# A change to a kernel

A Trainium2 kernel in raw Bass. Each change is traced through the code before it is run; then its result is given, and at the end why.

## The inputs

From the reference program:

~~~python
kernel_name = 'mk_xattn_seq_d1_seqx_r2_da25b8'
~~~

The reference program's inputs, by name, type and shape:

~~~text
x: float32 [4, 2048, 512]
ctx_1024: float32 [4, 77, 512]
mask_BxSxS2_bk1: bool [4, 2048, 77]
L0_xattn_wq: float32 [512, 512]
L0_xattn_wk: float32 [512, 512]
L0_xattn_wv: float32 [512, 512]
L0_xattn_wo: float32 [512, 512]
L0_xattn_gamma: float32 [512]
L0_xattn_beta: float32 [512]
~~~

## The kernel

This version passes the check below.

~~~python
import numpy as np
import concourse.bass as bass
from concourse import mybir
from contextlib import ExitStack
P = 128
NB, LQ, D, H, HD, LK = 4, 2048, 512, 16, 32, 77
KT = D // P
T = NB * LQ // P
NBLK = T // 4
TB = LQ // P
GW = 4 * LK
NG = 4
HH = H // 2
U = T // 2
SCALE = float(np.float32(1.0) / np.sqrt(np.float32(HD)))
EPS = 1e-5
MASKED = -3.0e38
XR = 2
NX = 4
YS = 2
def cross_attention_layernorm(nc, x, xT, ctxT, mask, wq, wk, wv, wo, gamma, beta, out):
    f32, f32r, bf16, u8 = mybir.dt.float32, mybir.dt.float32r, mybir.dt.bfloat16, mybir.dt.uint8
    ALU = mybir.AluOpType
    ACT = mybir.ActivationFunctionType
    AX = mybir.AxisListType
    x_v = x.rearrange("(t p) d -> t p d", p=P)
    out_v = out.rearrange("(t p) d -> t p d", p=P)
    def w_v(w):
        return w.rearrange("(k p) n -> p k n", p=P)
    ctx = ExitStack()
    with ctx:
        def sb(name, shape, dt=f32):
            return ctx.enter_context(nc.sbuf_tensor(name, shape, dt))
        def sem(name):
            return ctx.enter_context(nc.semaphore(name))
        wqh = sb("wqh", [P, KT, D], f32r)
        wql = sb("wql", [P, KT, D], f32r)
        woh = sb("woh", [P, KT, D], f32r)
        wol = sb("wol", [P, KT, D], f32r)
        kh = sb("kh", [P, NG, NB, GW], f32r)
        kl = sb("kl", [P, NG, NB, GW], f32r)
        vs = sb("vs", [LK, NB, D])
        msk = sb("msk", [P, 2, TB * LK], u8)
        mb = sb("mb", [P, 2, TB, LK], bf16)
        poison = sb("poison", [P, T])
        pf = sb("pf", [P, 2, TB])
        gam = sb("gam", [P, D])
        bet = sb("bet", [P, D])
        ident = sb("ident", [P, P])
        mhalf = sb("mhalf", [P, 1])
        xraw = sb("xraw", [P, NX, D])
        xh = sb("xh", [P, 2, KT, D], f32r)
        xl = sb("xl", [P, 2, KT, D], f32r)
        pr = sb("pr", [P, 2, H, LK])
        nm = sb("nm", [P, 2, H])
        sm = sb("sm", [P, 2, H])
        rec = sb("rec", [P, 2, H])
        ptr = sb("ptr", [LK, H, 2 * P])
        ah = sb("ah", [P, NG, 2 * P], f32r)
        al = sb("al", [P, NG, 2 * P], f32r)
        xres = sb("xres", [P, XR, D])
        st = sb("st", [P, 2, 6])
        mv = sb("mv", [P, 2, 2])
        rs = sb("rs", [P, 2, 3])
        ql0 = sb("ql0", [P, NG, D], f32r)
        with ExitStack() as start:
            def early(name, shape):
                return start.enter_context(nc.sbuf_tensor(name, shape, f32))
            wk_sb = early("wk_sb", [P, KT, D])
            wraw = early("wraw", [P, KT, D])
            wv_sb = early("wv_sb", [P, KT, D])
            ctx_sb = early("ctx_sb", [P, KT, NB * LK])
        qh0 = sb("qh0", [P, NG, D], f32r)
        qh1 = sb("qh1", [P, NG, D], f32r)
        ql1 = sb("ql1", [P, NG, D], f32r)
        z = sb("z", [P, 2, D])
        y = sb("y", [P, YS, D])
        qh, ql = (qh0, qh1), (ql0, ql1)
        bank = [ctx.enter_context(nc.psum_tensor(f"bank{i}", [P, 512], f32)) for i in range(8)]
        SB, PTB, AVB, MB = bank[0:2], bank[2:4], bank[4:6], bank[6:8]
        d_k = [sem(f"d_k{k}") for k in range(KT)]
        d_wv, d_wq, d_wo = (sem(n) for n in ("d_wv", "d_wq", "d_wo"))
        d_msk, d_gb = [sem(f"d_msk{i}") for i in range(2)], sem("d_gb")
        d_xt = [sem(f"d_xt{i}") for i in range(NX)]
        d_xr = [sem(f"d_xr{i}") for i in range(XR)]
        d_y = [sem(f"d_y{i}") for i in range(YS)]
        p_k, p_v, p_q, p_s, p_tp, p_pv, p_o = (
            sem(n) for n in ("p_k", "p_v", "p_q", "p_s", "p_tp", "p_pv", "p_o"))
        a_w, a_k, a_v, a_xh, a_qh, a_pt, a_exp, a_ah = (
            sem(n) for n in ("a_w", "a_k", "a_v", "a_xh", "a_qh", "a_pt", "a_exp", "a_ah"))
        v_z, v_w, v_k, v_mb, v_pf, v_ps, v_ql, v_st, v_max, v_sum, v_rec, v_norm, v_al, v_res, v_bs, v_bn, v_y = (
            sem(n) for n in ("v_z", "v_w", "v_k", "v_mb", "v_pf", "v_ps", "v_ql", "v_st", "v_max", "v_sum", "v_rec",
                             "v_norm", "v_al", "v_res", "v_bs", "v_bn", "v_y"))
        g_z, g_id, g_xl, g_c, g_ap, g_y = (
            sem(n) for n in ("g_z", "g_id", "g_xl", "g_c", "g_ap", "g_y"))
        def rstd_count(t):
            return 5 * min(t, T - 2) + 3 * max(t - T + 2, 0) + 3
        misc = [("q", i) for i in range(4)]
        for t in range(T + 3):
            misc += [("q", t + 4)] if t + 4 < T else []
            misc += [("o", t - 3)] if t >= 3 else []
        place = {use: n for n, use in enumerate(misc)}
        def misc_bank(use):
            return MB[place[use] % 2]
        def misc_free(pe, use):
            n = place[use] - 2
            if n < 0:
                return
            kind, i = misc[n]
            reader = {"q": v_ql, "o": v_res}[kind]
            pe.wait_ge(reader, i + 1)
        block = ctx.enter_context(nc.Block())
        @block.sync
        def _(sp):
            for k in range(KT):
                sp.dma_start(ctx_sb[:, k, :], ctxT[:, k, :]).then_inc(d_k[k], 16)
                sp.dma_start(wk_sb[:, k, :], w_v(wk)[:, k, :]).then_inc(d_k[k], 16)
            def load_slice(n):
                if n >= NX:
                    sp.wait_ge(g_xl, n - NX + 1)
                sp.dma_start(xraw[:, n % NX, :], xT[n // KT, :, n % KT, :]).then_inc(d_xt[n % NX], 16)
            def load_res(t):
                if t >= XR:
                    sp.wait_ge(v_res, t - XR + 1)
                sp.dma_start(xres[:, t % XR], x_v[t]).then_inc(d_xr[t % XR], 16)
            for n in range(4):
                load_slice(n)
            sp.dma_start(wraw[:], w_v(wq)).then_inc(d_wq, 16)
            sp.dma_start(wv_sb[:], w_v(wv)).then_inc(d_wv, 16)
            def load_mask(b):
                if b >= 2:
                    sp.wait_ge(v_ps, b - 1)
                sp.dma_start(msk[:, b % 2], mask[:, b * TB * LK:(b + 1) * TB * LK]).then_inc(d_msk[b % 2], 16)
            load_mask(0)
            for n in range(4, 8):
                load_slice(n)
            sp.wait_ge(v_w, 1)
            sp.dma_start(wraw[:], w_v(wo)).then_inc(d_wo, 16)
            for t in range(XR):
                load_res(t)
            sp.dma_start(gam[:], gamma.partition_broadcast(P)).then_inc(d_gb, 16)
            sp.dma_start(bet[:], beta.partition_broadcast(P)).then_inc(d_gb, 16)
            load_mask(1)
            for n in range(8, 11):
                load_slice(n)
            for t in range(T + 4):
                if t + 11 < 4 * NBLK:
                    load_slice(t + 11)
                if t in (TB, 2 * TB):
                    load_mask(t // TB + 1)
                if t >= 4:
                    o = t - 4
                    if o + XR < T:
                        load_res(o + XR)
                    if o < T - 2:
                        sp.wait_ge(g_y, o + 1)
                    else:
                        sp.wait_ge(v_y, 3 * (o - T + 3))
                    sp.dma_start(out_v[o], y[:, o % YS]).then_inc(d_y[o % YS], 16)
            for i in range(YS):
                sp.wait_ge(d_y[i], 16 * len(range(i, T, YS)))
        @block.tensor
        def _(pe):
            for k in range(KT):
                pe.wait_ge(d_k[k], 32)
                for g in range(NG):
                    mm = nc.tensor.matmul(bank[g][:, 0:NB * LK], wk_sb[:, k, g * P:(g + 1) * P], ctx_sb[:, k, :],
                                          start=(k == 0), stop=(k == KT - 1))
                    if k == KT - 1:
                        mm.then_inc(p_k, 1)
            def project_v(b):
                for k in range(KT):
                    last = nc.tensor.matmul(AVB[b % 2][0:LK, :], ctx_sb[:, k, b * LK:(b + 1) * LK], wv_sb[:, k, :],
                                            start=(k == 0), stop=(k == KT - 1))
                last.then_inc(p_v, 1)
            def project_q(i):
                blk, m = i // 4, i % 4
                misc_free(pe, ("q", i))
                pe.wait_ge(g_xl, 4 * (blk + 1))
                o = misc_bank(("q", i))
                n = 0
                for k in range(KT):
                    for w, s in ((wqh, xh), (wqh, xl), (wql, xh)):
                        last = nc.tensor.matmul(o[:], w[:, k, m * P:(m + 1) * P], s[:, blk % 2, k, :],
                                                start=(n == 0), stop=(n == 3 * KT - 1))
                        n += 1
                last.then_inc(p_q, 1)
            def scores(t, groups):
                blk, r = t // 4, t % 4
                for g in groups:
                    i = NG * t + g
                    pe.wait_ge(v_ql, 4 * blk + g + 1)
                    if i >= 2:
                        pe.wait_ge(v_st, i - 1)
                    o = SB[i % 2][:, 0:GW]
                    for n, (w, s) in enumerate(((qh, kh), (qh, kl), (ql, kh))):
                        last = nc.tensor.matmul(o, w[blk % 2][:, g, r * P:(r + 1) * P], s[:, g, t // TB, :],
                                                start=(n == 0), stop=(n == 2))
                    last.then_inc(p_s, 1)
            def transpose_p(t, half):
                pe.wait_ge(v_norm, 2 * t + half + 1)
                for G in (2 * half, 2 * half + 1):
                    i = 4 * t + G
                    if i >= 2:
                        pe.wait_ge(a_pt, i - 1)
                    for j in range(4):
                        last = nc.tensor.transpose(PTB[i % 2][0:LK, j * P:(j + 1) * P], pr[:, t % 2, 4 * G + j, :],
                                                   ident[:])
                    last.then_inc(p_tp, 1)
            def weigh_v(u):
                b = 2 * u // TB
                for p in range(2):
                    pe.wait_ge(a_pt, 8 * u + 4 + 2 * p + 2)
                    if u >= 1:
                        pe.wait_ge(v_al, 2 * (u - 1) + p + 1)
                    for g in (2 * p, 2 * p + 1):
                        for j in range(4):
                            h = 4 * g + j
                            last = nc.tensor.matmul(
                                AVB[p][HD * j:HD * (j + 1), (g % 2) * 2 * P:(g % 2 + 1) * 2 * P],
                                vs[:, b, h * HD:(h + 1) * HD], ptr[:, h, :], start=True, stop=True)
                    last.then_inc(p_pv, 1)
            def project_o(t):
                u, r = t // 2, t % 2
                misc_free(pe, ("o", t))
                o = misc_bank(("o", t))
                n = 0
                for k in range(KT):
                    if k % 2 == 0:
                        pe.wait_ge(v_al, 2 * u + k // 2 + 1)
                    for w, s in ((ah, woh), (ah, wol), (al, woh)):
                        last = nc.tensor.matmul(o[:], w[:, k, r * P:(r + 1) * P], s[:, k, :],
                                                start=(n == 0), stop=(n == 3 * KT - 1))
                        n += 1
                last.then_inc(p_o, 1)
            pe.wait_ge(a_w, 1)
            pe.wait_ge(v_w, 1)
            for i in range(4):
                project_q(i)
            pe.wait_ge(d_wv, 16)
            for b in range(NB):
                if b >= 2:
                    pe.wait_ge(a_v, b - 1)
                project_v(b)
            pe.wait_ge(v_k, 16)
            pe.wait_ge(g_id, 2)
            for t in range(T + 3):
                if t < T:
                    scores(t, (0, 1))
                if 1 <= t <= T:
                    transpose_p(t - 1, 0)
                if t + 4 < T:
                    project_q(t + 4)
                if t < T:
                    scores(t, (2, 3))
                if 1 <= t <= T:
                    transpose_p(t - 1, 1)
                if t == 3:
                    pe.wait_ge(a_w, 2)
                    pe.wait_ge(v_w, 2)
                if t >= 3:
                    project_o(t - 3)
                if 2 <= t <= T and t % 2 == 0:
                    if t == 2:
                        pe.wait_ge(a_v, NB)
                    weigh_v(t // 2 - 1)
        @block.scalar
        def _(act):
            def keep(dst, src):
                return nc.scalar.activation(dst, src, ACT.Copy)
            def keep_x(n):
                act.wait_ge(d_xt[n % NX], 16 * (n // NX + 1))
                if n // KT >= 2:
                    act.wait_ge(p_q, 4 * (n // KT - 1))
                keep(xh[:, n // KT % 2, n % KT, :], xraw[:, n % NX, :]).then_inc(a_xh, 1)
            for n in range(4):
                keep_x(n)
            act.wait_ge(v_z, 1)
            act.wait_ge(d_wq, 16)
            keep(wqh[:], wraw[:]).then_inc(a_w, 1)
            for g in range(NG):
                act.wait_ge(p_k, g + 1)
                for j in range(4):
                    rows = slice(32 * j, 32 * j + 32)
                    keep(kh[rows, g, :, j * LK:(j + 1) * LK],
                         bank[g][rows, 0:NB * LK].rearrange("p (b k) -> p b k", b=NB)).then_inc(a_k, 1)
            for n in range(4, 8):
                keep_x(n)
            def keep_q(i):
                blk, m = i // 4, i % 4
                act.wait_ge(p_q, i + 1)
                if i == 0:
                    act.wait_ge(p_k, NG)
                if i == 4:
                    act.wait_ge(v_w, 2)
                if blk >= 2:
                    act.wait_ge(p_s, 4 * NG * (blk - 1))
                keep(qh[blk % 2][:, m, :], misc_bank(("q", i))[:]).then_inc(a_qh, 1)
            def keep_pt(t, G):
                i = 4 * t + G
                u = t // 2
                act.wait_ge(p_tp, i + 1)
                if u >= 1:
                    act.wait_ge(p_pv, 2 * (u - 1) + G // 2 + 1)
                keep(ptr[:, 4 * G:4 * G + 4, (t % 2) * P:(t % 2 + 1) * P],
                     PTB[i % 2][0:LK, :].rearrange("p (h q) -> p h q", h=4)).then_inc(a_pt, 1)
            def exps(t, half):
                act.wait_ge(v_max, 2 * t + half + 1)
                for h in range(HH * half, HH * half + HH):
                    s = pr[:, t % 2, h, :]
                    last = nc.scalar.activation(s, s, ACT.Exp, bias=nm[:, t % 2, h:h + 1], scale=1.0)
                last.then_inc(a_exp, 1)
            def keep_a(u, p):
                act.wait_ge(p_pv, 2 * u + p + 1)
                if u >= 1:
                    act.wait_ge(p_o, 2 * u)
                keep(ah[:, 2 * p:2 * p + 2, :], AVB[p][:].rearrange("p (g q) -> p g q", g=2)).then_inc(a_ah, 1)
            for i in range(4):
                keep_q(i)
            for b in range(NB):
                act.wait_ge(p_v, b + 1)
                keep(vs[:, b], AVB[b % 2][0:LK, :]).then_inc(a_v, 1)
            for t in range(T + 3):
                if t >= 3 and t % 2 == 1:
                    keep_a((t - 3) // 2, 0)
                    keep_a((t - 3) // 2, 1)
                if 1 <= t <= T:
                    keep_pt(t - 1, 0)
                    keep_pt(t - 1, 1)
                if t < T:
                    exps(t, 0)
                if t == 0:
                    act.wait_ge(d_wo, 16)
                    keep(woh[:], wraw[:]).then_inc(a_w, 1)
                if t + 4 < T:
                    keep_q(t + 4)
                if t + 8 < 4 * NBLK:
                    keep_x(t + 8)
                if 1 <= t <= T:
                    keep_pt(t - 1, 2)
                    keep_pt(t - 1, 3)
                if t < T:
                    exps(t, 1)
        @block.vector
        def _(dve):
            nc.vector.memset(kh[:].bitcast(f32), 0.0).then_inc(v_z, 1)
            dve.wait_ge(a_w, 1)
            nc.vector.tensor_tensor(wql[:], wraw[:], wqh[:].bitcast(f32), ALU.subtract).then_inc(v_w, 1)
            dve.wait_ge(g_z, 1)
            for g in range(NG):
                for j in range(4):
                    rows = slice(32 * j, 32 * j + 32)
                    dve.wait_ge(a_k, 4 * g + j + 1)
                    nc.vector.tensor_tensor(kl[rows, g, :, j * LK:(j + 1) * LK],
                                            bank[g][rows, 0:NB * LK].rearrange("p (b k) -> p b k", b=NB),
                                            kh[rows, g, :, j * LK:(j + 1) * LK].bitcast(f32),
                                            ALU.subtract).then_inc(v_k, 1)
            def mask_bias(b):
                dve.wait_ge(d_msk[b % 2], 16 * (b // 2 + 1))
                nc.vector.tensor_scalar(mb[:, b % 2].rearrange("p t k -> p (t k)"), msk[:, b % 2],
                                        MASKED, None, ALU.mult).then_inc(v_mb, 1)
            def mask_all(b):
                ts = slice(b * TB, (b + 1) * TB)
                nc.vector.tensor_reduce(pf[:, 0], msk[:, b % 2].rearrange("p (t k) -> p t k", k=LK), AX.X,
                                        ALU.min).then_inc(v_pf, 1)
                dve.wait_ge(v_pf, 2 * b + 1)
                nc.vector.tensor_scalar(pf[:, 1], pf[:, 0], MASKED, 10.0, ALU.mult, ALU.mult).then_inc(v_pf, 1)
                dve.wait_ge(v_pf, 2 * b + 2)
                nc.vector.tensor_tensor(poison[:, ts], pf[:, 1], pf[:, 1], ALU.subtract).then_inc(v_ps, 1)
            def low_q(i):
                blk, m = i // 4, i % 4
                dve.wait_ge(a_qh, i + 1)
                nc.vector.tensor_tensor(ql[blk % 2][:, m, :], misc_bank(("q", i))[:],
                                        qh[blk % 2][:, m, :].bitcast(f32), ALU.subtract).then_inc(v_ql, 1)
            def mask_max(t, half):
                if half == 0:
                    dve.wait_ge(v_mb, t // TB + 1)
                if t >= 2:
                    dve.wait_ge(p_tp, 4 * (t - 2) + 2 * half + 2)
                for g in (2 * half, 2 * half + 1):
                    i = NG * t + g
                    dve.wait_ge(p_s, i + 1)
                    nc.vector.scalar_tensor_tensor(
                        out=pr[:, t % 2, 4 * g:4 * g + 4, :], in0=SB[i % 2][:, 0:GW].rearrange("p (h k) -> p h k", h=4),
                        scalar=SCALE, in1=mb[:, t // TB % 2, t % TB, :].unsqueeze(1).broadcast_to([P, 4, LK]),
                        op0=ALU.mult, op1=ALU.add).then_inc(v_st, 1)
                dve.wait_ge(v_st, NG * t + 2 * half + 2)
                nc.vector.tensor_reduce(nm[:, t % 2, HH * half:HH * half + HH], pr[:, t % 2, HH * half:HH * half + HH, :],
                                        AX.X, ALU.max, negate=True).then_inc(v_max, 1)
            def normalise(t, half):
                hs = slice(HH * half, HH * half + HH)
                n = 2 * t + half + 1
                dve.wait_ge(a_exp, n)
                nc.vector.tensor_reduce(sm[:, t % 2, hs], pr[:, t % 2, hs, :], AX.X, ALU.add).then_inc(v_sum, 1)
                dve.wait_ge(v_sum, n)
                nc.vector.reciprocal(rec[:, t % 2, hs], sm[:, t % 2, hs]).then_inc(v_rec, 1)
                dve.wait_ge(v_rec, n)
                nc.vector.tensor_tensor(pr[:, t % 2, hs, :], pr[:, t % 2, hs, :],
                                        rec[:, t % 2, hs].unsqueeze(2).broadcast_to([P, HH, LK]),
                                        ALU.mult).then_inc(v_norm, 1)
            def low_a(u, p):
                dve.wait_ge(a_ah, 2 * u + p + 1)
                nc.vector.tensor_tensor(al[:, 2 * p:2 * p + 2, :], AVB[p][:].rearrange("p (g q) -> p g q", g=2),
                                        ah[:, 2 * p:2 * p + 2, :].bitcast(f32), ALU.subtract).then_inc(v_al, 1)
            def residual(t):
                dve.wait_ge(p_o, t + 1)
                dve.wait_ge(d_xr[t % XR], 16 * (t // XR + 1))
                if 2 <= t < T:
                    dve.wait_ge(g_ap, min(t - 1, T - 2))
                nc.vector.tensor_tensor(z[:, t % 2], misc_bank(("o", t))[:], xres[:, t % XR, :],
                                        ALU.add).then_inc(v_res, 1)
                dve.wait_ge(v_res, t + 1)
                nc.vector.bn_stats(st[:, t % 2], z[:, t % 2]).then_inc(v_bs, 1)
                dve.wait_ge(v_bs, t + 1)
                nc.vector.bn_aggr(mv[:, t % 2], st[:, t % 2]).then_inc(v_bn, 1)
                if t >= T - 2:
                    w, n = t % YS, 3 * (t - T + 2)
                    dve.wait_ge(g_c, rstd_count(t))
                    dve.wait_ge(d_y[w], 16 * (t // YS))
                    nc.vector.tensor_scalar(y[:, w], z[:, t % 2], rs[:, t % 2, 2:3], rs[:, t % 2, 1:2],
                                            ALU.add, ALU.mult).then_inc(v_y, 1)
                    dve.wait_ge(v_y, n + 1)
                    nc.vector.tensor_tensor(y[:, w], y[:, w], gam[:], ALU.mult).then_inc(v_y, 1)
                    dve.wait_ge(v_y, n + 2)
                    nc.vector.tensor_tensor(y[:, w], y[:, w], bet[:], ALU.add).then_inc(v_y, 1)
            mask_bias(0)
            for i in range(4):
                low_q(i)
            for t in range(T + 4):
                if t < T:
                    mask_max(t, 0)
                if t >= 3 and t % 2 == 1 and (t - 3) // 2 < U:
                    low_a((t - 3) // 2, 0)
                    low_a((t - 3) // 2, 1)
                if 1 <= t <= T:
                    normalise(t - 1, 1)
                if t == 0:
                    dve.wait_ge(a_w, 2)
                    nc.vector.tensor_tensor(wol[:], wraw[:], woh[:].bitcast(f32), ALU.subtract).then_inc(v_w, 1)
                if t >= 4:
                    residual(t - 4)
                if t + 4 < T:
                    low_q(t + 4)
                if t % TB == 8 and t // TB + 1 < NB:
                    mask_bias(t // TB + 1)
                if t < T:
                    mask_max(t, 1)
                if t % TB == 2 and t < T:
                    mask_all(t // TB)
                if t < T:
                    normalise(t, 0)
        @block.gpsimd
        def _(pool):
            nc.gpsimd.memset(kl[:].bitcast(f32), 0.0).then_inc(g_z, 1)
            nc.gpsimd.memset(mhalf[:], -0.5)
            nc.gpsimd.memset(ident[:], 0.0).then_inc(g_id, 1)
            pool.wait_ge(g_id, 1)
            nc.gpsimd.affine_select(out=ident[:], in_=ident[:], compare_op=ALU.not_equal, fill=1.0, base=0,
                                    pattern=[[-1, P]], channel_multiplier=1).then_inc(g_id, 1)
            def low_x(n):
                pool.wait_ge(a_xh, n + 1)
                if n // KT >= 2:
                    pool.wait_ge(p_q, 4 * (n // KT - 1))
                nc.gpsimd.tensor_tensor(xl[:, n // KT % 2, n % KT, :], xraw[:, n % NX, :],
                                        xh[:, n // KT % 2, n % KT, :].bitcast(f32), ALU.subtract).then_inc(g_xl, 1)
            for n in range(8):
                low_x(n)
            pool.wait_ge(d_gb, 32)
            for t in range(T + 4):
                if t + 8 < 4 * NBLK:
                    low_x(t + 8)
                if t < 4:
                    continue
                o = t - 4
                e, w = o % 2, o % YS
                pool.wait_ge(v_ps, o // TB + 1)
                pool.wait_ge(v_bn, o + 1)
                nc.gpsimd.tensor_scalar(rs[:, e, 0:1], mv[:, e, 1:2], EPS, poison[:, o:o + 1], ALU.add,
                                        ALU.add).then_inc(g_c, 1)
                nc.gpsimd.tensor_scalar(rs[:, e, 2:3], mv[:, e, 0:1], -1.0, 1.0, ALU.mult,
                                        ALU.mult).then_inc(g_c, 1)
                pool.wait_ge(g_c, rstd_count(o) - 1)
                nc.gpsimd.tensor_tensor(rs[:, e, 1:2], rs[:, e, 0:1], mhalf[:], ALU.pow).then_inc(g_c, 1)
                if o >= T - 2:
                    continue
                pool.wait_ge(g_c, rstd_count(o))
                if o >= YS:
                    pool.wait_ge(d_y[w], 16 * (o // YS))
                nc.gpsimd.tensor_scalar(y[:, w], z[:, e], rs[:, e, 2:3], rs[:, e, 1:2],
                                        ALU.add, ALU.mult).then_inc(g_ap, 1)
                pool.wait_ge(g_ap, o + 1)
                nc.gpsimd.tensor_tensor(y[:, w], y[:, w], gam[:], ALU.mult).then_inc(g_c, 2)
                pool.wait_ge(g_c, rstd_count(o) + 2)
                nc.gpsimd.tensor_tensor(y[:, w], y[:, w], bet[:], ALU.add).then_inc(g_y, 1)
def kernel(x, ctx_1024, mask_BxSxS2_bk1, L0_xattn_wq, L0_xattn_wk, L0_xattn_wv, L0_xattn_wo,
           L0_xattn_gamma, L0_xattn_beta):
    import concourse.bacc as bacc
    from concourse.bass_utils import run_bass_kernel_spmd
    nc = bacc.Bacc("TRN2", target_bir_lowering=False, num_devices=1, dynamic_dma_scratch_size=1024)
    c = np.ascontiguousarray
    x2 = np.asarray(x).reshape(NB * LQ, D)
    arrays = {
        "x": c(x2),
        "xT": c(x2.reshape(NBLK, 512, KT, P).transpose(0, 3, 2, 1)),
        "ctxT": c(np.asarray(ctx_1024).reshape(NB * LK, KT, P).transpose(2, 1, 0)),
        "mask": c(np.asarray(mask_BxSxS2_bk1).reshape(T, P, LK).transpose(1, 0, 2).reshape(P, T * LK)),
        "wq": c(L0_xattn_wq), "wk": c(L0_xattn_wk), "wv": c(L0_xattn_wv), "wo": c(L0_xattn_wo),
        "gamma": c(L0_xattn_gamma), "beta": c(L0_xattn_beta),
    }
    args = [nc.dram_tensor(n, a.shape, mybir.dt.from_np(a.dtype), kind="ExternalInput").ap() for n, a in arrays.items()]
    out = nc.dram_tensor("out", [NB * LQ, D], mybir.dt.float32, kind="ExternalOutput").ap()
    cross_attention_layernorm(nc, *args, out)
    r = run_bass_kernel_spmd(nc, [arrays], core_ids=[0])
    return r.results[0]["out"].reshape(NB, LQ, D)
~~~

## The check

Each version is built for the chip and then run in the instruction-level simulator with its race detector on. The run must end, and the outputs must be finite and agree with the reference within bounds. A version can fail by a data race, a semaphore race, a deadlock, NaN or inf, wrong values, a read of memory that it has not written, or a refusal by the build. The simulator fills memory that was never written with NaN and refuses most reads of bytes that still belong to an earlier tile. The race detector takes semaphore waits and drains, with what follows from them, as order. Queue order serves between TensorE's matmuls and transposes, except in the row-tile case below; on another engine it does not order a compute instruction's write after an earlier compute instruction's read, whatever the distance. It also counts as data races, when nothing orders them, two engines on one PSUM bank and 32-partition quadrant, reads included; two matmuls from different row tiles of one tiling mode into one bank and quadrant; and two Pool instructions in which different Q7 cores both read or both write the same 16 partitions, the cores being counted from each operand's start partition. A wait on an engine's compute instruction covers its earlier compute instructions. Most reads of SBUF or PSUM bytes last written under another tensor's name are refused, padding included.

## Change 1, to the kernel above

~~~diff
--- before.py
+++ after.py
@@ -88,13 +88,11 @@
             sem(n) for n in ("p_k", "p_v", "p_q", "p_s", "p_tp", "p_pv", "p_o"))
         a_w, a_k, a_v, a_xh, a_qh, a_pt, a_exp, a_ah = (
             sem(n) for n in ("a_w", "a_k", "a_v", "a_xh", "a_qh", "a_pt", "a_exp", "a_ah"))
-        v_z, v_w, v_k, v_mb, v_pf, v_ps, v_ql, v_st, v_max, v_sum, v_rec, v_norm, v_al, v_res, v_bs, v_bn, v_y = (
+        v_z, v_w, v_k, v_mb, v_pf, v_ps, v_ql, v_st, v_max, v_sum, v_rec, v_al, v_res, v_bs, v_bn, v_ap, v_y = (
             sem(n) for n in ("v_z", "v_w", "v_k", "v_mb", "v_pf", "v_ps", "v_ql", "v_st", "v_max", "v_sum", "v_rec",
-                             "v_norm", "v_al", "v_res", "v_bs", "v_bn", "v_y"))
-        g_z, g_id, g_xl, g_c, g_ap, g_y = (
-            sem(n) for n in ("g_z", "g_id", "g_xl", "g_c", "g_ap", "g_y"))
-        def rstd_count(t):
-            return 5 * min(t, T - 2) + 3 * max(t - T + 2, 0) + 3
+                             "v_al", "v_res", "v_bs", "v_bn", "v_ap", "v_y"))
+        g_z, g_id, g_xl, g_norm, g_c, g_ap, g_y = (
+            sem(n) for n in ("g_z", "g_id", "g_xl", "g_norm", "g_c", "g_ap", "g_y"))
         misc = [("q", i) for i in range(4)]
         for t in range(T + 3):
             misc += [("q", t + 4)] if t + 4 < T else []
@@ -143,19 +141,19 @@
             load_mask(1)
             for n in range(8, 11):
                 load_slice(n)
-            for t in range(T + 4):
+            for t in range(T + 5):
                 if t + 11 < 4 * NBLK:
                     load_slice(t + 11)
                 if t in (TB, 2 * TB):
                     load_mask(t // TB + 1)
-                if t >= 4:
-                    o = t - 4
-                    if o + XR < T:
-                        load_res(o + XR)
+                if 4 <= t and t - 4 + XR < T:
+                    load_res(t - 4 + XR)
+                if t >= 5:
+                    o = t - 5
                     if o < T - 2:
                         sp.wait_ge(g_y, o + 1)
                     else:
-                        sp.wait_ge(v_y, 3 * (o - T + 3))
+                        sp.wait_ge(v_y, 2 * (o - T + 3))
                     sp.dma_start(out_v[o], y[:, o % YS]).then_inc(d_y[o % YS], 16)
             for i in range(YS):
                 sp.wait_ge(d_y[i], 16 * len(range(i, T, YS)))
@@ -198,7 +196,7 @@
                                                 start=(n == 0), stop=(n == 2))
                     last.then_inc(p_s, 1)
             def transpose_p(t, half):
-                pe.wait_ge(v_norm, 2 * t + half + 1)
+                pe.wait_ge(g_norm, 2 * t + half + 1)
                 for G in (2 * half, 2 * half + 1):
                     i = 4 * t + G
                     if i >= 2:
@@ -387,17 +385,13 @@
                 dve.wait_ge(v_st, NG * t + 2 * half + 2)
                 nc.vector.tensor_reduce(nm[:, t % 2, HH * half:HH * half + HH], pr[:, t % 2, HH * half:HH * half + HH, :],
                                         AX.X, ALU.max, negate=True).then_inc(v_max, 1)
-            def normalise(t, half):
+            def row_sums(t, half):
                 hs = slice(HH * half, HH * half + HH)
                 n = 2 * t + half + 1
                 dve.wait_ge(a_exp, n)
                 nc.vector.tensor_reduce(sm[:, t % 2, hs], pr[:, t % 2, hs, :], AX.X, ALU.add).then_inc(v_sum, 1)
                 dve.wait_ge(v_sum, n)
                 nc.vector.reciprocal(rec[:, t % 2, hs], sm[:, t % 2, hs]).then_inc(v_rec, 1)
-                dve.wait_ge(v_rec, n)
-                nc.vector.tensor_tensor(pr[:, t % 2, hs, :], pr[:, t % 2, hs, :],
-                                        rec[:, t % 2, hs].unsqueeze(2).broadcast_to([P, HH, LK]),
-                                        ALU.mult).then_inc(v_norm, 1)
             def low_a(u, p):
                 dve.wait_ge(a_ah, 2 * u + p + 1)
                 nc.vector.tensor_tensor(al[:, 2 * p:2 * p + 2, :], AVB[p][:].rearrange("p (g q) -> p g q", g=2),
@@ -405,50 +399,56 @@
             def residual(t):
                 dve.wait_ge(p_o, t + 1)
                 dve.wait_ge(d_xr[t % XR], 16 * (t // XR + 1))
-                if 2 <= t < T:
-                    dve.wait_ge(g_ap, min(t - 1, T - 2))
                 nc.vector.tensor_tensor(z[:, t % 2], misc_bank(("o", t))[:], xres[:, t % XR, :],
                                         ALU.add).then_inc(v_res, 1)
                 dve.wait_ge(v_res, t + 1)
                 nc.vector.bn_stats(st[:, t % 2], z[:, t % 2]).then_inc(v_bs, 1)
                 dve.wait_ge(v_bs, t + 1)
                 nc.vector.bn_aggr(mv[:, t % 2], st[:, t % 2]).then_inc(v_bn, 1)
-                if t >= T - 2:
-                    w, n = t % YS, 3 * (t - T + 2)
-                    dve.wait_ge(g_c, rstd_count(t))
-                    dve.wait_ge(d_y[w], 16 * (t // YS))
-                    nc.vector.tensor_scalar(y[:, w], z[:, t % 2], rs[:, t % 2, 2:3], rs[:, t % 2, 1:2],
-                                            ALU.add, ALU.mult).then_inc(v_y, 1)
-                    dve.wait_ge(v_y, n + 1)
-                    nc.vector.tensor_tensor(y[:, w], y[:, w], gam[:], ALU.mult).then_inc(v_y, 1)
-                    dve.wait_ge(v_y, n + 2)
-                    nc.vector.tensor_tensor(y[:, w], y[:, w], bet[:], ALU.add).then_inc(v_y, 1)
+            def standardise(o):
+                w = o % YS
+                dve.wait_ge(g_c, 3 * o + 3)
+                if o >= YS:
+                    dve.wait_ge(d_y[w], 16 * (o // YS))
+                nc.vector.tensor_scalar(y[:, w], z[:, o % 2], rs[:, o % 2, 2:3], rs[:, o % 2, 1:2],
+                                        ALU.add, ALU.mult).then_inc(v_ap, 1)
+            def gain_and_shift(o):
+                w, n = o % YS, 2 * (o - T + 2)
+                dve.wait_ge(v_ap, o + 1)
+                nc.vector.tensor_tensor(y[:, w], y[:, w], gam[:], ALU.mult).then_inc(v_y, 1)
+                dve.wait_ge(v_y, n + 1)
+                nc.vector.tensor_tensor(y[:, w], y[:, w], bet[:], ALU.add).then_inc(v_y, 1)
             mask_bias(0)
             for i in range(4):
                 low_q(i)
             for t in range(T + 4):
+                if 1 <= t <= T:
+                    row_sums(t - 1, 1)
                 if t < T:
                     mask_max(t, 0)
                 if t >= 3 and t % 2 == 1 and (t - 3) // 2 < U:
                     low_a((t - 3) // 2, 0)
                     low_a((t - 3) // 2, 1)
-                if 1 <= t <= T:
-                    normalise(t - 1, 1)
                 if t == 0:
                     dve.wait_ge(a_w, 2)
                     nc.vector.tensor_tensor(wol[:], wraw[:], woh[:].bitcast(f32), ALU.subtract).then_inc(v_w, 1)
+                if t >= 5:
+                    standardise(t - 5)
                 if t >= 4:
                     residual(t - 4)
+                if t == T + 2:
+                    gain_and_shift(T - 2)
+                if t < T:
+                    row_sums(t, 0)
+                    mask_max(t, 1)
                 if t + 4 < T:
                     low_q(t + 4)
                 if t % TB == 8 and t // TB + 1 < NB:
                     mask_bias(t // TB + 1)
-                if t < T:
-                    mask_max(t, 1)
                 if t % TB == 2 and t < T:
                     mask_all(t // TB)
-                if t < T:
-                    normalise(t, 0)
+            standardise(T - 1)
+            gain_and_shift(T - 1)
         @block.gpsimd
         def _(pool):
             nc.gpsimd.memset(kl[:].bitcast(f32), 0.0).then_inc(g_z, 1)
@@ -463,35 +463,44 @@
                     pool.wait_ge(p_q, 4 * (n // KT - 1))
                 nc.gpsimd.tensor_tensor(xl[:, n // KT % 2, n % KT, :], xraw[:, n % NX, :],
                                         xh[:, n // KT % 2, n % KT, :].bitcast(f32), ALU.subtract).then_inc(g_xl, 1)
-            for n in range(8):
-                low_x(n)
-            pool.wait_ge(d_gb, 32)
-            for t in range(T + 4):
-                if t + 8 < 4 * NBLK:
-                    low_x(t + 8)
-                if t < 4:
-                    continue
-                o = t - 4
-                e, w = o % 2, o % YS
+            def normalise(t, half):
+                hs = slice(HH * half, HH * half + HH)
+                n = 2 * t + half + 1
+                pool.wait_ge(v_rec, n)
+                nc.gpsimd.tensor_tensor(pr[:, t % 2, hs, :], pr[:, t % 2, hs, :],
+                                        rec[:, t % 2, hs].unsqueeze(2).broadcast_to([P, HH, LK]),
+                                        ALU.mult).then_inc(g_norm, 1)
+            def deviation(o):
+                e = o % 2
                 pool.wait_ge(v_ps, o // TB + 1)
                 pool.wait_ge(v_bn, o + 1)
                 nc.gpsimd.tensor_scalar(rs[:, e, 0:1], mv[:, e, 1:2], EPS, poison[:, o:o + 1], ALU.add,
                                         ALU.add).then_inc(g_c, 1)
                 nc.gpsimd.tensor_scalar(rs[:, e, 2:3], mv[:, e, 0:1], -1.0, 1.0, ALU.mult,
                                         ALU.mult).then_inc(g_c, 1)
-                pool.wait_ge(g_c, rstd_count(o) - 1)
+                pool.wait_ge(g_c, 3 * o + 1)
                 nc.gpsimd.tensor_tensor(rs[:, e, 1:2], rs[:, e, 0:1], mhalf[:], ALU.pow).then_inc(g_c, 1)
-                if o >= T - 2:
-                    continue
-                pool.wait_ge(g_c, rstd_count(o))
-                if o >= YS:
-                    pool.wait_ge(d_y[w], 16 * (o // YS))
-                nc.gpsimd.tensor_scalar(y[:, w], z[:, e], rs[:, e, 2:3], rs[:, e, 1:2],
-                                        ALU.add, ALU.mult).then_inc(g_ap, 1)
+            def gain_and_shift(o):
+                w = o % YS
+                pool.wait_ge(v_ap, o + 1)
+                nc.gpsimd.tensor_tensor(y[:, w], y[:, w], gam[:], ALU.mult).then_inc(g_ap, 1)
                 pool.wait_ge(g_ap, o + 1)
-                nc.gpsimd.tensor_tensor(y[:, w], y[:, w], gam[:], ALU.mult).then_inc(g_c, 2)
-                pool.wait_ge(g_c, rstd_count(o) + 2)
                 nc.gpsimd.tensor_tensor(y[:, w], y[:, w], bet[:], ALU.add).then_inc(g_y, 1)
+            for n in range(8):
+                low_x(n)
+            for t in range(T + 4):
+                if 1 <= t <= T:
+                    normalise(t - 1, 1)
+                if t + 8 < 4 * NBLK:
+                    low_x(t + 8)
+                if t >= 4:
+                    deviation(t - 4)
+                if t < T:
+                    normalise(t, 0)
+                if 5 <= t < T + 3:
+                    if t == 5:
+                        pool.wait_ge(d_gb, 32)
+                    gain_and_shift(t - 5)
 def kernel(x, ctx_1024, mask_BxSxS2_bk1, L0_xattn_wq, L0_xattn_wk, L0_xattn_wv, L0_xattn_wo,
            L0_xattn_gamma, L0_xattn_beta):
     import concourse.bacc as bacc
~~~

### Trace

1. The hunks in order.
- Semaphores: `v_norm` goes, `v_ap` and `g_norm` come, and `rstd_count` goes.
- Sync: the loop runs to `T + 5`, the store of tile o moves to trip o+5, and the last two stores wait `v_y` at 2 per tile.
- PE: `transpose_p` waits `g_norm`.
- DVE: `normalise` becomes `row_sums` (`sm`, `rec`). `residual` loses its `g_ap` wait and its tail. `standardise` (`z`, `rs`, `y`, `v_ap`) and `gain_and_shift` (`y`, `v_y`) are new.
- DVE loop: reordered, with `gain_and_shift(T - 2)` at `t == T + 2` and two calls after the loop.
- Pool: `normalise` on `pr`, `deviation` with 3 `g_c` per tile, `gain_and_shift` on `y`, and a later `d_gb` wait.

2. Constants: T = 4*2048/128 = 64, TB = 16, U = 32. DVE and Pool loops cover t = 0..67, Sync 0..68.

3. Is `pr` ordered between engines? `row_sums(t, half)` waits `a_exp` n, reduces, waits `v_sum` n, then increments `v_rec`. Pool waits `v_rec` n before rewriting `pr`, so both the exps and the DVE read come first. The call order (0,0), (0,1), (1,0) gives n = 1, 2, 3 on both engines. PE waits `g_norm` n. `mask_max(t)` rewrites the slot only after `p_tp` of tile t-2. That closes `pr`.

4. May `rec[:, t % 2]` be overwritten while Pool still reads it? The reciprocal for t+2 follows `a_exp`, which follows `v_max`, and that `mask_max` waited `p_tp` of t, itself behind `g_norm` of t. Closed. `sm` is covered by later `v_sum` waits, which cover earlier DVE instructions.

5. Is Pool `normalise` legal? All operands are SBUF f32, 128 partitions from 0, shape [P,8,77]. No PSUM is touched, which the Trainium skill's GPSIMD page requires of Pool. Each core keeps to its own 16 partitions.

6. `z` without the `g_ap` wait: the reader is now `standardise(t-2)` on DVE, in trip t+3. `residual(t-1)` follows it and does `dve.wait_ge(v_res, t)`, which covers that earlier read before `residual(t)` writes the slot in trip t+4. The `bn_stats` read of t-2 is covered by its `v_bs` wait.

7. `mv` and `rs`: `standardise(t-2)` waited `g_c` at 3(t-2)+3, so Pool's reads of `mv` end before `bn_aggr(t)`. `deviation(t)` waits `v_bn` t+1, behind `standardise(t-2)` on DVE, so `rs` is free. The wait `g_c` 3o+1 covers the first small op, the writer of `rs[:, e, 0:1]`, which is all the pow needs beside `mhalf`. `standardise` at 3o+3 covers the negated mean as well.

8. `y`: `standardise(o)` waits `d_y[w]` at 16*(o//2), the store of o-2. Pool's multiply waits `v_ap` o+1, its add waits `g_ap` o+1, and the store waits `g_y` o+1. For o = 10: `d_y[0]` 80, `v_ap` 11, `g_ap` 11, `g_y` 11. `gam` and `bet` are behind `d_gb` at Pool t = 5. DVE gets that order through `g_c` of later deviations.

9. Does `y` or `z` collide with the early tensors? They reuse space around `ctx_sb`, which only PE reads. `residual(0)` waits `p_o` 1, after the last `project_v`. Closed.

10. Does the reordered DVE loop block in trip 0? `mask_max(0,0)` waits for scores. `wol` waits `a_w` 2, which ACT issues after `exps(0,0)`. `row_sums(0,0)` waits `a_exp` 1. `mask_max(0,1)` needs scores (2,3), which PE reaches after `project_q(4)`, needing `v_ql` 3, already given. Pool's `low_x(8)` needs `keep_x(8)`, after `keep_q(4)`, which needs `v_w` 2. No cycle.

11. Middle trip, t = 20. `row_sums(19,1)` needs `exps(19,1)` of ACT trip 19. `row_sums(20,0)` needs `exps(20,0)`, behind `keep_pt(19,0)` and (19,1), which need `transpose_p(19,0)` and so `normalise(19,0)`, Pool trip 19. That one sits behind `low_x(27)` (ACT trip 19) and `deviation(15)` (`residual(15)`, DVE trip 19). `standardise(15)` needs `deviation(15)`. `project_q(24)` needs `low_q(23)`, DVE trip 19. `residual(16)` needs `project_o(16)`, PE trip 19. All reach back, none forward.

12. Last trips, with `v_ap` counted. `standardise(t - 5)` runs for t = 5..67, so `standardise(61)` is in t = 66 and `standardise(62)` in t = 67. Its only increment is one per call. After `standardise(61)` the value is 62.

13. In t = 66 DVE next runs `residual(62)`, then `if t == T + 2: gain_and_shift(T - 2)`, since T + 2 = 66. With o = 62 this issues `dve.wait_ge(v_ap, o + 1)`, that is, 63. Could anything else raise `v_ap`? Pool and Sync only wait on other names, and Pool only reads `v_ap`. The 63rd increment belongs to `standardise(62)`, issued by this same DVE queue in trip 67, behind the wait. DVE can never pass it.

14. Consequences: `v_y` stays 0, Sync waits `v_y` 2 for tile 62 for ever, and tile 63 never gets `residual`. Pool finishes `gain_and_shift(61)` at t = 66, then waits `v_bn` 64 in trip 67. The removed line pattern, in which apply and gain sat together inside `residual(t)`, had no such split.

15. Does anything fail before this? Misc bank hand-over at the end: o57 needs `v_ql` 64 from trip 59, and o58 needs `v_res` 57 from DVE trip 60. Both are met. Mask slots and `mb` keep their waits, `mask_bias` now following `mask_max(t,1)`. No race or NaN source appears in steps 3 to 11.

16. Weighing: the one fault found is certain on every schedule, a wait at `v_ap` 63 placed one trip ahead of its only producer. The earlier trips should run clean, so the forecast is that the run stops with DVE blocked in trip 66.

Verdict before the run: it deadlocks (chance of passing: 2 in 100).

### Result

The version deadlocked.

~~~text
DeadlockException: Deadlock detected!
simulate(): machine quiescent with 10 timeline(s) still parked — deadlock:
  Core 0: DVE waits for an instruction of its own.
  Core 0: DVE is stuck at I-10601 (TensorTensor, kernel.py:418): v_ap (Sem148) is 62 and must be >= 63. DVE I-10606 (TensorScalarPtr, kernel.py:413) would add 1, but comes 3 instructions after this wait, on the same engine; 1 more instruction would add to it.
  Core 0: PL is stuck at I-11699 (TensorScalarPtr, kernel.py:477): v_bn (Sem147) is 63 and must be >= 64. DVE I-10613 (BNStatsAggregate, kernel.py:407) would add 1, but comes 7 instructions after I-10601, where DVE is stuck.
  Core 0: ACT is stuck at I-11709 (EventSemaphore, just after kernel.py:268): barrier_Pool_Activation_PE_DVE_SP_release (Sem97) is 0 and must be >= 1. PL I-11718 (EventSemaphore) would add 4, but comes 6 instructions after I-11699, where PL is stuck.
  Core 0: PE is stuck at I-11711 (EventSemaphore, just after kernel.py:230): barrier_Pool_Activation_PE_DVE_SP_release (Sem97) is 0 and must be >= 1. PL I-11718 (EventSemaphore) would add 4, but comes 6 instructions after I-11699, where PL is stuck.
~~~

## Trying a fix

Step 13 found it: DVE's `v_ap` wait for 63 (kernel.py:418) stands at 62 because `standardise(62)`, I-10606, follows in trip 67. Pool's `v_bn` wait for 64 is only a consequence. The guard must be `T + 3`, behind that producer; the other calls already follow theirs.

~~~diff
--- before.py
+++ after.py
@@ -437,5 +437,5 @@
                 if t >= 4:
                     residual(t - 4)
-                if t == T + 2:
+                if t == T + 3:
                     gain_and_shift(T - 2)
                 if t < T:
~~~

In trip 67 `standardise(62)` raises `v_ap` to 63 before the moved call waits for it. `v_y` then reaches 2, and 4 after tile 63, the counts Sync awaits. `residual(63)` runs between the two, but touches neither `y` nor its counts. `y[:, 0]` stays reserved until the store of tile 62. What remains is a race in the reordered trips that the deadlock hid; the recounted waits on `z`, `rs`, `mv` and `pr` make that unlikely. Chance of passing: 91 in 100.

The patched version passed the check.

The run confirms that the tail ends and that the reordered trips pass the race detector and the value check; the patched version was not run on a chip. The patch cures the fault: the gain moves behind its producer and no wait is added or loosened. It gives up nothing of the change, except that tile 62's gain and shift now also follow `residual(63)`. A place between `standardise(t - 5)` and `residual(t - 4)` would avoid that.

## Why change 1 failed

The deciding rule comes from the code and the message: a queue cannot pass a wait whose only remaining producers it issues later. Before the change, no such wait existed in the tail: `residual(t)` issued apply, gain and shift together, each behind the increment that it waits for.

A chip would hang too: the Trainium skill's PSUM and TensorE pages give VectorE a strict FIFO queue. The chip case was not run.

The trace in hindsight. The forecast of the deadlock was right. Steps 12 and 13 decided it by the count after `standardise(61)` and the trip of the next producer, and both of these hold. One clause of step 13 is false: that Pool only waits on other names. Pool's `gain_and_shift` does wait on `v_ap`, as the same sentence goes on to say, but Pool never raises it, so the conclusion stands. Step 14 also named the Pool wait that the message shows.

The pass of the patched version settles the doubts closed in steps 3 to 11 and 15 as far as the check goes: `pr`, `rec`, `z`, `rs` and `y` across engines, the reordered trips, and the last bank hand-overs. The trace named no second fault, and the run showed none.

To carry over. When a stage is moved one trip later in a software-pipelined loop, recompute the trip of every special-cased tail call that consumes it, and, where only its own queue raises the semaphore, compare its wait value with the increments that queue has issued before that point.
